# A change to a kernel

A Trainium2 kernel in raw Bass. Each change is traced through the code before it is run; then its result is given, and at the end why.

## The inputs

The reference program's inputs, by name, type and shape:

~~~text
x: float32 [32, 128, 128]
ctx_1024: float32 [32, 128, 128]
mask_BxS2_if1: int32 [32, 128]
L0_attn_W_in: float32 [128, 512]
L0_attn_conv_w: float32 [256, 1, 4]
L0_attn_conv_b: float32 [256]
L0_attn_W_x: float32 [256, 96]
L0_attn_W_dt: float32 [64, 256]
L0_attn_b_dt: float32 [256]
L0_attn_W_out: float32 [256, 128]
L0_attn_A_log: float32 [256, 16]
L0_attn_D: float32 [256]
L0_xattn_Wq: float32 [128, 128]
L0_xattn_Wk: float32 [128, 128]
L0_xattn_Wv: float32 [128, 128]
L0_xattn_Wo: float32 [128, 128]
L0_xattn_bo: float32 [128]
L0_ffn_gate_w: float32 [8, 128]
L0_ffn_w1: float32 [8, 512, 128]
L0_ffn_w2: float32 [8, 128, 512]
L0_ffn_w3: float32 [8, 512, 128]
~~~

## The kernel

This version passes the check below. Parts that the changes do not touch are left out, as marked.

~~~python
import concourse.bass as bass
from concourse import mybir
from contextlib import ExitStack
F32 = mybir.dt.float32
BF16 = mybir.dt.bfloat16
I32 = mybir.dt.int32
U32 = mybir.dt.uint32
ALU = mybir.AluOpType
ACT = mybir.ActivationFunctionType
AX = mybir.AxisListType
P = 128
B, L, D = 32, 128, 128
S = 4
G = B // S
T = S * L
DIN, NST, DTR, KCONV = 256, 16, 64, 4
H, HD = 16, 8
AHEAD = 3
E, F = 8, 512
# ... lines 20 to 30 stand in the diff
        def sb(name, shape, dt=F32):
            return ctx.enter_context(nc.sbuf_tensor(name, shape, dt))
        def sem(name):
            return ctx.enter_context(nc.semaphore(name))
        ident = sb("ident", [P, P])
# ... lines 36 to 40 left out
        w_bc = sb("w_bc", [P, 2, 3, 2 * NST])
        w_dt = sb("w_dt", [DTR, DIN])
        b_dt = sb("b_dt", [P, 2])
        w_out = sb("w_out", [P, 2, D])
        a_log = sb("a_log", [P, 2, NST])
        a_neg = sb("a_neg", [P, 2, NST])
        d_col = sb("d_col", [P, 2])
        d_diag = sb("d_diag", [P, 2, P])
        sel32 = sb("sel32", [96, 2 * NST])
        sel = sb("sel", [96, 2 * NST, P], BF16)
# ... lines 51 to 57 left out
        rope = sb("rope", [P, 4, L])
        causal = sb("causal", [P, L])
        mask_b = sb("mask_b", [P, T], I32)
# ... lines 61 to 63 left out
        eps_col = sb("eps_col", [P, 1])
        one_col = sb("one_col", [P, 1])
        iota8 = sb("iota8", [P, E])
        hot = sb("hot", [P, H])
# ... lines 68 to 74 stand in the diff
        sres = sb("sres", [P, 2, T])
        bc3 = sb("bc3", [96, T], BF16)
        bc_rest = sb("bc_rest", [96, T])
        bc_mid = sb("bc_mid", [96, T], BF16)
# ... lines 79 to 88 left out
        yg = zabs
        sx = sb("sx", [P, S, D])
        stats = sb("stats", [P, S, 6])
        mv = sb("mv", [P, S, 2])
        lnv = sb("lnv", [P, S])
        rstd = sb("rstd", [P, S])
        x1 = sb("x1", [P, S, D])
        x1b = sb("x1b", [P, S, D])
        cn = sb("cn", [P, S, D])
# ... lines 98 to 101 left out
        qk = sb("qk", [P, 2, T])
        k_heads = scan[:, 0].rearrange("p a b t -> p (a b) t")
        ao_own = scan[:, 1, 0].rearrange("p b (j q) -> p b j q", j=4)
        v = sb("v", [P, S, D])
        pad = sb("pad", [P, T])
        mbias = sb("mbias", [P, S, L], BF16)
        smax = sb("smax", [P, 2, H])
        nmax = sb("nmax", [P, 2, H])
        den = sb("den", [P, 2, H])
        prob = sb("prob", [P, 2, 4, 4, L])
        w2 = prob[:, :, :, :, :].rearrange("p a j c m -> p (a j) c m")
# ... lines 113 to 119 stand in the diff
        m8 = sb("m8", [P, S, 8])
        i8 = sb("i8", [P, S, 8], U32)
        idxf = sb("idxf", [P, S, 2])
        oh = sb("oh", [P, S, 2, E])
# ... lines 124 to 130 left out
        gsum = sb("gsum", [P, S, 2])
        gates_all = sb("gates_all", [P, B, 2])
        base = sb("base", [P, E])
        rank = sb("rank", [P, S, E])
# ... lines 135 to 148 stand in the diff
        full = u[:, 0:2, :].rearrange("p h t -> p (h t)")[:, 0:(E) * B].rearrange("p (a b) -> p a b", b=B)
# ... lines 150 to 175 stand in the diff
        pair = ctx.enter_context(nc.psum_tensor("pair", [P, 2, 512], F32))
# ... lines 177 to 184 stand in the diff
        b_ps b_sb bu_sb a_ps h_sb c_ps hc_sb y_sum yg_sb o_ps
# ... lines 186 to 194 stand in the diff
        mr = a["mask"].rearrange("(g t) -> g t", t=T)
        outr = out.rearrange("(g s) t d -> g t s d", s=S)
        block = ctx.enter_context(nc.Block())
        W_LOADS = []
        def load(dst, src):
            W_LOADS.append((dst, src))
        load(w_in[:, :], a["W_in"])
        load(conv_taps, a["conv_w"].partition_broadcast(P))
        load(conv_b[:, :], a["conv_b"])
        load(w_dtl[:, :, :], a["W_x"][:, :, 0:DTR])
        for r in range(3):
            load(w_bc[:, :, r, :], a["W_x"][:, :, DTR:DTR + 2 * NST])
        load(w_dt[:, :], a["W_dt"])
        load(b_dt[:, :], a["b_dt"])
        load(w_out[:, :, :], a["W_out"])
        load(a_log[:, :, :], a["A_log"])
        load(d_col[:, :], a["D"])
        for dst, n in ((wqT, "WqT"), (wqrT, "WqrT"), (wkT, "WkT"), (wkrT, "WkrT"), (wvT, "WvT"), (woT, "WoT")):
            load(dst[:, :], a[n])
        load(bo_b[:, :], a["bo"].partition_broadcast(P))
        load(rope[:, :, :], a["rope"])
        load(gate_wT[:, :], a["gate_wT"])
# ... lines 217 to 230 stand in the diff
            def mask_in(g):
                sp.dma_start(mask_b[:, :], mr[bass.ds(g, 1)].rearrange("a t -> (a t)").partition_broadcast(P)).then_inc(s["mask_load"], 16)
            group_in(0, cn, cr, "ctx_load")
            mask_in(0)
            for dst, src in ((w1, a["w1T"]), (w3, a["w3T"])):
                sp.dma_start(dst[:, :, :], src).then_inc(s["w13_load"], 16)
            with sp.Fori(0, G - 1) as g:
                sp.wait_ge(s["cT_ps"], g + 1)
                plain(sp)
                group_in(g + 1, cn, cr, "ctx_load")
                sp.wait_ge(s["ln_sum"], 1 + g * 2 + 1)
                plain(sp)
                group_in(g + 1, xn, xr, "x_load")
                sp.wait_ge(s["pad_sb"], 1 + g + 1)
                plain(sp)
# ... lines 246 to 276 stand in the diff
            early(pool, "pad_sb delta_sb bu_sb x2_sent")
            cs = [0]
            def link(ins):
# ... lines 280 to 286 stand in the diff
            link(g_.memset(causal[:, :], 0.0))
            link(g_.affine_select(out=causal[:, :], in_=causal[:, :], compare_op=ALU.is_ge, fill=NEG, base=0,
                                  pattern=[[-1, L]], channel_multiplier=1))
            link(g_.memset(ones_b[:, :], 1.0))
# ... lines 291 to 296 stand in the diff
            link(g_.memset(ones8[:, :], 1.0))
# ... lines 298 to 304 stand in the diff
                pool.wait_ge(s["softp"], g + 1)
                pool.wait_ge(s["a_ps"], 1 + g * 2 * NST)
                g_.tensor_tensor(delta[:, :, :], zpos[:, :, :], zabs[:, :, :], ALU.add).then_inc(s["delta_sb"], 1)
                pool.wait_ge(s["delta_sb"], 1 + g + 1)
                g_.tensor_tensor(du[:, :, :], delta[:, :, :], u[:, :, :], ALU.mult).then_inc(s["du_sb"], 1)
                pool.wait_ge(s["du_sb"], g + 1)
                plain(pool)
                for h in range(2):
                    last = g_.memset(delta[:, h, :].rearrange("p (s t) -> p s t", s=S)[:, :, 0:1], RESET)
                    last.then_inc(s["delta_set"], 1)
                for n in range(NST):
                    pool.wait_ge(s["b_sb"], 1 + g * NST + n + 1)
                    pool.wait_ge(s["h_sb"], 1 + g * 2 * NST + max(0, 2 * n - 2))
                    g_.tensor_tensor(bu[:, n % 2], du[:, :, :], b_row[:, n % (AHEAD + 1), :].unsqueeze(1).broadcast_to((P, 2, T)),
                                     ALU.mult).then_inc(s["bu_sb"], 1)
                pool.wait_ge(s["mask_load"], g * 16 + 16)
                plain(pool)
                g_.tensor_scalar(pad[:, :], mask_b[:, :], 0.0, NEG, ALU.is_equal, ALU.mult).then_inc(s["pad_sb"], 1)
                pool.wait_ge(s["pad_sb"], 1 + g + 1)
                pool.wait_ge(s["s_ps"], 1 + g * 8)
                g_.tensor_tensor(mbias[:, :, :], pad[:, :].rearrange("p (s t) -> p s t", s=S),
                                 causal[:, :].unsqueeze(1).broadcast_to((P, S, L)), ALU.add).then_inc(s["mask_sb"], 1)
                for i in (1, 0):
                    pool.wait_ge(s["rot_sb"], g * 4 + 4 - 2 * i)
                    g_.tensor_tensor(qk[:, i, :], rot[:, 2 * i, :], rot[:, 2 * i + 1, :], ALU.add).then_inc(s["qk_sb"], 1)
                pool.wait_ge(s["x1_sb"], g * S + S)
                pool.wait_ge(s["ln_sum"], 1 + g * 2)
                g_.tensor_tensor(x1b[:, :, :], x1[:, :, :], bo_b[:, :].unsqueeze(1).broadcast_to((P, S, D)), ALU.add).then_inc(s["x1b_sb"], 1)
            def scatter(g):
                pool.wait_ge(s["pos_sb"], 1 + g + 1)
                plain(pool)
                for t in range(S):
                    for k in range(2):
                        pool.indirect_dma_start(xg[:, :], bass.IndirectOffsetOnAxis(ap=pos[:, t, k:k + 1], axis=0),
                                                x2[:, t, :], None).then_inc(s["scat"], 16)
                pool.wait_ge(s["scat"], (g + 1) * 2 * S * 16)
                pool.sem_inc(s["x2_sent"], 1)
            work(0)
            with pool.Fori(1, G) as g:
# ... lines 344 to 370 stand in the diff
            def silus(m):
                nc.scalar.preload_act_table_set("silu_and_others")
                for h in range(2):
                    act.wait_ge(s["conv_ps"], m * 2 + h + 1)
                    A(u[:, h, :], bank[h], ACT.Silu, bias=conv_b[:, h:h + 1]).then_inc(s["u_sb"], 1)
                for h in range(2):
                    act.wait_ge(s["res_ps"], m * 2 + h + 1)
                    A(sres[:, h, :], bank[6 + h], ACT.Silu).then_inc(s["sres_sb"], 1)
                nc.scalar.preload_act_table_set("natural_log_exp_and_others")
# ... lines 380 to 398 left out
            def b_out(m, n):
                act.wait_ge(s["b_ps"], m * NST + n + 1)
                act.wait_ge(s["bu_sb"], 1 + m * NST + max(0, n - AHEAD))
                A(b_row[:, n % (AHEAD + 1), :], bank[n % 2], ACT.Copy).then_inc(s["b_sb"], 1)
            def decay(m, n):
                for h in range(2):
                    act.wait_ge(s["h_sb"], 1 + m * 2 * NST + max(0, 2 * n + h - 1))
# ... lines 406 to 411 left out
            def group(g, last):
                for n in range(1, NST):
# ... lines 414 to 416 left out
                def ln_scale(k):
                    act.wait_ge(s["ln_var"], g * 2 + k + 1)
                    A(lnv[:, :], mv[:, :, 1], ACT.Ln, bias=eps_col[:, :]).then_inc(s["ln_log"], 1)
                    act.wait_ge(s["ln_log"], g * 2 + k + 1)
                    A(rstd[:, :], lnv[:, :], ACT.Exp, scale=-0.5).then_inc(s["ln_rstd"], 1)
# ... lines 422 to 467 left out
                act.wait_ge(s["route"], 1 + g * ROUTER_LINKS + GAPS)
# ... lines 469 to 479 left out
            with act.Fori(0, G - 1) as g:
                group(g, False)
            group(G - 1, True)
            def x_out(j, b):
                act.wait_ge(s["xsT_ps"], 1 + j + 1)
                A(xsT[:, b, :], bank[7][:, b * P:(b + 1) * P], ACT.Copy).then_inc(s["xsT_sb"], 1)
            def silu(j, b):
                act.wait_ge(s["up_ps"], 1 + 2 * j + 1)
                A(sl[:, b, :], bank[b], ACT.Silu).then_inc(s["silu_sb"], 1)
            nc.scalar.preload_act_table_set("silu_and_others")
# ... lines 490 to 492 left out
            act.wait_ge(s["up_ps"], 1 + 2)
            x_out(2, 0)
            silu(1, 1)
            with act.Fori(0, NT // 2) as it:
                for b in range(2):
                    j = it * 2 + b
                    act.wait_ge(s["gT_ps"], j + 1)
# ... lines 500 to 505 stand in the diff
                act.wait_ge(s["f_log"], g + 1)
                A(rstd[:, :], lnv[:, :], ACT.Exp, scale=-0.5).then_inc(s["f_rstd"], 1)
        @block.vector
        def _(dve):
# ... lines 510 to 531 stand in the diff
                dve.wait_ge(s["ln_sum"], 1 + g * 2 + k + 1)
                for t in added:
                    end = v_.bn_stats(stats[:, t, :], sx[:, t, :])
                end.then_inc(s["ln_stat"], 1)
                dve.wait_ge(s["ln_stat"], g * 2 + k + 1)
                plain(dve)
                for t in range(S):
                    end = v_.bn_aggr(mv[:, t, :], stats[:, t, :])
# ... lines 540 to 546 stand in the diff
            def bc_low(m):
                dve.wait_ge(s["bc_mid_s"], m + 1)
                TT(bc3[64:96, :], bc_rest[64:96, :], bc_mid[64:96, :], ALU.subtract).then_inc(s["bc3_sb"], 1)
                v_.tensor_copy(bc3[32:64, :], bc_mid[32:64, :]).then_inc(s["bc3_sb"], 1)
            def states(m, n):
                dve.wait_ge(s["hc_sb"], 1 + m * NST + max(0, n - 1))
                for h in range(2):
                    dve.wait_ge(s["a_ps"], 1 + m * 2 * NST + 2 * n + h + 1)
                    dve.wait_ge(s["bu_sb"], 1 + m * NST + n + 1)
                    v_.tensor_tensor_scan(hst[:, n % 2, h, :], bank[6 + h], bu[:, n % 2, h, :], 0.0, ALU.mult, ALU.add).then_inc(s["h_sb"], 1)
            def group(g, last):
                def times_c(n):
                    dve.wait_ge(s["h_sb"], 1 + g * 2 * NST + 2 * n + 2)
                    dve.wait_ge(s["c_ps"], g * NST + n + 1)
                    dve.wait_ge(s["y_sum"], 1 + g * NST + max(0, n - 1))
                    TT(hc[:, n % 2], hst[:, n % 2], bank[2 + n % 2].unsqueeze(1).broadcast_to((P, 2, T)), ALU.mult).then_inc(s["hc_sb"], 1)
                for n in range(2, NST):
                    times_c(n - 2)
                    states(g, n)
                times_c(NST - 2)
                times_c(NST - 1)
                dve.wait_ge(s["y_sum"], 1 + g * NST + NST)
                dve.wait_ge(s["sres_sb"], g * 2 + 2)
                TT(yg[:, :, :], y_ps, sres[:, :, :], ALU.mult).then_inc(s["yg_sb"], 1)
                dve.wait_ge(s["o_ps"], g + 1)
                layer_norm(bank[0].rearrange("p (s d) -> p s d", s=S), xn, x1, g, 0)
                for n, i in enumerate((2, 3, 0, 1)):
                    bk = 2 + i
                    dve.wait_ge(s["proj_ps"], g * 4 + n + 1)
                    TT(rot[:, i, :].rearrange("p (s t) -> p s t", s=S), bank[bk].rearrange("p (s t) -> p s t", s=S),
                       rope[:, i, :].unsqueeze(1).broadcast_to((P, S, L)), ALU.mult).then_inc(s["rot_sb"], 1)
                dve.wait_ge(s["qk_sb"], g * 2 + 2)
                for j in range(4):
                    v_.tensor_scalar(k_heads[:, j, :], qk[:, 1, :], own[:, j:j + 1], None, ALU.mult).then_inc(s["k_heads_sb"], 1)
                def maxima(t, k):
# ... lines 582 to 584 left out
                    v_.tensor_reduce(out=smax[:, t % 2, hs], in_=sc, axis=AX.X, op=ALU.max).then_inc(s["s_max"], 1)
                    dve.wait_ge(s["s_max"], g * 8 + 2 * t + k + 1)
                    v_.tensor_scalar(nmax[:, t % 2, hs], smax[:, t % 2, hs], -1.0, None, ALU.mult).then_inc(s["s_neg"], 1)
                def normed(t, k):
# ... lines 589 to 593 left out
                    TT(pr, pr, rden[:, t % 2, hs].unsqueeze(2).broadcast_to((P, 8, L)), ALU.mult).then_inc(s["pn_sb"], 1)
                def own_heads(t):
                    dve.wait_ge(s["pv_ps"], g * 4 * S + 4 * t + 4)
                    TT(ao_own[:, t % 2], bank[t % 2].rearrange("p (j q) -> p j q", j=4), own[:, :].unsqueeze(2).broadcast_to((P, 4, L)),
                       ALU.mult).then_inc(s["ao_own_sb"], 1)
                    dve.wait_ge(s["ao_own_sb"], g * S + t + 1)
                    v_.tensor_reduce(out=aoT[:, t * L:(t + 1) * L], in_=ao_own[:, t % 2].rearrange("p j q -> p q j"), axis=AX.X,
                                     op=ALU.add).then_inc(s["aoT_sb"], 1)
# ... lines 602 to 620 left out
                TT(sx[:, 0:S - 1, :], bank[2][:, 0:(S - 1) * D].rearrange("p (s d) -> p s d", d=D), x1b[:, 0:S - 1, :], ALU.add).then_inc(s["ln_part"], 1)
                dve.wait_ge(s["ln_part"], g + 1)
                plain(dve)
                for t in range(S - 1):
                    v_.bn_stats(stats[:, t, :], sx[:, t, :])
# ... lines 626 to 628 left out
                layer_norm(bank[3].rearrange("p (s d) -> p s d", s=S), x1b, x2, g, 1, range(S - 1, S))
                c = [0]
                def step(ins, wait=True):
                    c[0] += 1
                    ins.then_inc(s["route"], 1)
                    if wait:
                        dve.wait_ge(s["route"], 1 + g * ROUTER_LINKS + c[0])
# ... lines 636 to 642 stand in the diff
                step(v_.tensor_copy(lg[:, :, :], bank[2][:, 0:S * E].rearrange("p (s e) -> p s e", s=S)))
                plain(dve)
                for t in range(S):
                    end = v_.max(m8[:, t, :], lg[:, t, :])
                step(end, False)
                step(v_.scalar_tensor_tensor(lab[:, :, :], lg[:, :, :], -1.0, lg[:, :, :], ALU.mult, ALU.max))
                plain(dve)
                for t in range(S):
                    end = v_.max_index(i8[:, t, :], m8[:, t, :], lg[:, t, :])
                step(end, False)
                mm = m8[:, :, 0:2].unsqueeze(3).broadcast_to((P, S, 2, E))
                step(TT(fac[:, :, :, :], both(lab[:, :, :]), mm, ALU.max), False)
                step(TT(gap[:, :, :, :], mm, both(lg[:, :, :]), ALU.subtract))
                assert c[0] == GAPS
                step(v_.tensor_copy(idxf[:, :, :], i8[:, :, 0:2]), False)
                step(v_.tensor_scalar(thr[:, :, :, :], fac[:, :, :, :], 0.02, None, ALU.mult))
                step(TT(oh[:, :, :, :], iota8[:, :].unsqueeze(1).unsqueeze(1).broadcast_to((P, S, 2, E)),
                        idxf[:, :, :].unsqueeze(3).broadcast_to((P, S, 2, E)), ALU.is_equal))
# ... lines 661 to 677 stand in the diff
                step(TT(gexp[:, :, :, :], gexp[:, :, :, :], keep[:, :, :, :], ALU.mult))
                step(v_.tensor_reduce(out=gsum[:, :, :], in_=gexp[:, :, :, :], axis=AX.X, op=ALU.add))
                step(v_.reciprocal(gates_all[:, bass.ds(g * S, S), :], gsum[:, :, :]))
                assert c[0] == ROUTER_LINKS
            bc_residue(0)
            bc_low(0)
            states(0, 0)
            states(0, 1)
# ... lines 686 to 694 stand in the diff
                ins.then_inc(s["table_link"], 1)
                dve.wait_ge(s["table_link"], k[0])
            N2 = NT + 8
            tlink(TT(cnt[:, :], base[:, :], erow[:, :], ALU.subtract))
# ... lines 699 to 748 stand in the diff
                dve.wait_ge(s["f_stat"], g + 1)
                plain(dve)
                for t in range(S):
                    end = v_.bn_aggr(mv[:, t, :], stats[:, t, :])
# ... lines 753 to 773 stand in the diff
                    last = TR(bank[7][:, t * L:(t + 1) * L], xn[:, t, :], ident[:, :])
                last.then_inc(s["xT_ps"], 1)
            def conv(m):
                pe.wait_ge(s["xT_sb"], m + 1)
                for h in range(2):
                    for k in range(KCONV):
                        last = MM(bank[h].rearrange("p (s t) -> p s t", s=S), w_conv[:, k, h * P:(h + 1) * P], xT[:, :, k:k + L],
# ... lines 781 to 799 left out
            def row_b(m, n):
                pe.wait_ge(s["b_sb"], 1 + m * NST + max(0, n - 1))
                MM(bank[n % 2], sel[:, n, :], bc3[:, :], start=True, stop=True).then_inc(s["b_ps"], 1)
# ... lines 803 to 808 left out
            def group(g, final):
                def row_c(n):
                    pe.wait_ge(s["hc_sb"], 1 + g * NST + max(0, n - 1))
                    MM(bank[2 + n % 2], sel[:, NST + n, :], bc3[:, :], start=True, stop=True).then_inc(s["c_ps"], 1)
                pe.wait_ge(s["pos_sb"], 1 + g)
                row_c(0)
                for n in range(NST):
                    if n + 1 < NST:
# ... lines 817 to 819 left out
                    pe.wait_ge(s["hc_sb"], 1 + g * NST + n + 1)
# ... lines 821 to 838 left out
                pe.wait_ge(s["x1_sb"], g * S + S)
# ... lines 840 to 862 left out
                def head_t(t, c):
# ... lines 864 to 866 left out
                    for j in range(4):
                        last = TR(bank[6 + c % 2][:, j * L:(j + 1) * L], prob[:, t % 2, c, j, :], ident[:, :])
# ... lines 869 to 875 left out
                def out_proj(ts, b):
                    pe.wait_ge(s["aoT_sb"], g * S + ts[-1] + 1)
                    for t in ts:
                        last = MM(bank[b][:, t * D:(t + 1) * D], aoT[:, t * L:(t + 1) * L], woT[:, :], start=True, stop=True)
# ... lines 880 to 908 left out
                    head_v(t, 3)
                out_proj((S - 1,), 3)
                if not final:
# ... lines 912 to 918 stand in the diff
                    last = MM(bank[2][:, t * E:(t + 1) * E], x2T[:, t * L:(t + 1) * L], gate_wT[:, :], start=True, stop=True)
                last.then_inc(s["lg_ps"], 1)
                if not final:
                    for n in range(2, AHEAD + 1):
                        row_b(g + 1, n)
                pe.wait_ge(s["route"], 1 + g * ROUTER_LINKS + CHOSEN)
# ... lines 925 to 942 left out
            with pe.Fori(0, G - 1) as g:
                group(g, False)
            group(G - 1, True)
# ... lines 946 to 952 stand in the diff
                MM(bank[b], xsT[:, b, :], w1[:, bass.ds(e, 1), :].rearrange("p a f -> p (a f)"), start=True, stop=True).then_inc(s["up_ps"], 1)
                MM(bank[2 + b], xsT[:, b, :], w3[:, bass.ds(e, 1), :].rearrange("p a f -> p (a f)"), start=True, stop=True).then_inc(s["up_ps"], 1)
            def gated_t(j, b):
                pe.wait_ge(s["gate_sb"], 1 + j + 1)
                for c in range(FC):
                    last = TR(bank[4 + b][:, c * P:(c + 1) * P], gg[:, b, c * P:(c + 1) * P], ident[:, :])
                last.then_inc(s["gT_ps"], 1)
            def down(j, b):
                e = pe.value_load(table[0:1, 0, bass.ds(j, 1)], min_val=0, max_val=E - 1)
                pe.wait_ge(s["gT_sb"], j + 1)
                pe.wait_ge(s["y_sb"], 1 + j)
                for c in range(FC):
                    last = MM(bank[6][:, b * P:(b + 1) * P], gT[:, b, c, :], w2[:, bass.ds(e, 1), c, :].rearrange("p a d -> p (a d)"),
                              start=(c == 0), stop=(c == FC - 1))
                last.then_inc(s["y_ps_s"], 1)
            pe.wait_ge(s["table_sb"], 1)
# ... lines 969 to 976 left out
            with pe.Fori(0, NT // 4) as it:
                for b in range(4):
                    j = it * 4 + b
                    rows_t(j + 3, 1 - b % 2, it + (b + 3) // 4, (b + 3) % 4)
# ... lines 981 to 983 left out
def kernel(**inputs):
# ... lines 985 to 994 left out
    ang = (np.arange(L, dtype=np.float32)[:, None] * theta[None, :]).astype(np.float32)
    cos = np.repeat(np.tile(np.cos(ang).T, (H, 1)), 2, axis=0)
# ... lines 997 to 1017 left out
~~~

## The check

Each version is built for the chip and then run in the instruction-level simulator with its race detector on. The run must end, and the outputs must be finite and agree with the reference within bounds. A version can fail by a data race, a semaphore race, a deadlock, NaN or inf, wrong values, a read of memory that it has not written, or a refusal by the build. The simulator fills memory that was never written with NaN and refuses most reads of bytes that still belong to an earlier tile. The race detector takes semaphore waits and drains, with what follows from them, as order. Queue order serves between TensorE's matmuls and transposes, except in the row-tile case below; on another engine it does not order a compute instruction's write after an earlier compute instruction's read, whatever the distance. It also counts as data races, when nothing orders them, two engines on one PSUM bank and 32-partition quadrant, reads included; two matmuls from different row tiles of one tiling mode into one bank and quadrant; and two Pool instructions in which different Q7 cores both read or both write the same 16 partitions, the cores being counted from each operand's start partition. A wait on an engine's compute instruction covers its earlier compute instructions. Most reads of SBUF or PSUM bytes last written under another tensor's name are refused, padding included.

## Change 1, to the kernel above

~~~diff
--- before.py
+++ after.py
@@ -20,11 +20,12 @@
 FC = F // P
 STRIDE = B * L + P
 NT = (2 * B * L + E * (P - 1)) // P + 1
-NT += -NT % 4
+NT += -NT % 8
+ROW = D + 2
 EPS = 1e-5
 NEG = -1e30
 RESET = 1e25
-ROUTER_LINKS, GAPS, CHOSEN = 21, 7, 11
+ROUTER_LINKS, GAPS, CHOSEN = 24, 7, 11
 def build(nc, a, out):
     ctx = ExitStack()
     with ctx:
@@ -68,7 +69,8 @@
         own = sb("own", [P, 4])
         tri = sb("tri", [P, P], BF16)
         ones_b = sb("ones_b", [P, P], BF16)
-        zrow = sb("zrow", [P, D])
+        zrow = sb("zrow", [P, ROW])
+        tok2 = sb("tok2", [P, S])
         xn = sb("xn", [P, S, D])
         xT = sb("xT", [P, S, KCONV - 1 + L])
         u = sb("u", [P, 2, T])
@@ -113,7 +115,7 @@
         pT = sb("pT", [P, 2, 4, L])
         rden = sb("rden", [P, 2, H])
         aoT = sb("aoT", [P, T])
-        x2 = sb("x2", [P, S, D])
+        x2 = sb("x2", [P, S, ROW])
         x2_all = sb("x2_all", [P, B, D])
         x2T = sb("x2T", [P, T])
         lg = sb("lg", [P, S, E])
@@ -135,14 +137,7 @@
         prk = sb("prk", [P, S, 2, E])
         posf = sb("posf", [P, S, 2])
         pos = sb("pos", [P, S, 2], I32)
-        posf_all = sb("posf_all", [P, B, 2])
-        idxf_all = sb("idxf_all", [P, B, 2])
-        shift = sb("shift", [P, E])
-        part = sb("part", [P, B, 2])
-        pos_all = sb("pos_all", [P, B, 2], I32)
-        tail_f = sb("tail_f", [P, E])
         tail_i = sb("tail_i", [P, E], I32)
-        pcol = sb("pcol", [P, 1])
         erow = sb("erow", [P, E])
         cnt = sb("cnt", [P, E])
         k128 = sb("k128", [P, B])
@@ -150,26 +145,27 @@
         ntile = sb("ntile", [P, E])
         ones8 = sb("ones8", [P, E])
         cum = sb("cum", [P, E])
-        lastt = sb("lastt", [1, 1])
-        jrow = sb("jrow", [1, NT + 8])
-        jc = sb("jc", [1, NT + 8])
-        ind = sres[0:1, 0:2, :].rearrange("p h t -> p (h t)")[:, 0:(NT + 8) * E].rearrange("p (a b) -> p a b", b=E)
-        jump = sb("jump", [1, E])
-        wsum = yg[0:1, 0:2, :].rearrange("p h t -> p (h t)")[:, 0:(NT + 8) * E].rearrange("p (a b) -> p a b", b=E)
-        t_e = sb("t_e", [1, NT + 8])
-        t_row = sb("t_row", [1, NT + 8])
-        t_tmp = sb("t_tmp", [1, NT + 8])
-        table = sb("table", [1, 2, NT + 8], I32)
-        xs = qk[:, 0, :].rearrange("p (b d) -> p b d", b=4)
-        xsT = qk[:, 1, 0:2 * P].rearrange("p (b n) -> p b n", b=2)
+        jrow = sb("jrow", [P, NT + 8])
+        ind = sres[:, 0:2, :].rearrange("p h t -> p (h t)")[:, 0:(NT + 8) * E].rearrange("p (a b) -> p a b", b=E)
+        jump = sb("jump", [P, E])
+        wsum = yg[:, 0:2, :].rearrange("p h t -> p (h t)")[:, 0:(NT + 8) * E].rearrange("p (a b) -> p a b", b=E)
+        t_e = sb("t_e", [P, NT + 8])
+        t_row = sb("t_row", [P, NT + 8])
+        j128 = sb("j128", [P, NT + 8])
+        table = sb("table", [P, 2, NT + 8], I32)
+        free = qk[:, :, :].rearrange("p i t -> p (i t)")
+        xs = free[:, 0:4 * ROW].rearrange("p (b d) -> p b d", b=4)
+        xsT = free[:, 4 * ROW:4 * ROW + 2 * P].rearrange("p (b n) -> p b n", b=2)
         sl = zabs
         gg = zpos
         gT = delta[:, :, :].rearrange("p b (c n) -> p b c n", c=FC)
-        ys = aoT[:, 0:2 * D].rearrange("p (b d) -> p b d", b=2)
-        idx = sb("idx", [P, 2, 2 * S], I32)
+        ys = aoT[:, 0:4 * D].rearrange("p (b d) -> p b d", b=4)
+        spare = sb("spare", [P, 8])
+        place = sb("place", [P, 8])
+        dest = sb("dest", [P, 8], I32)
         yk = [x[:, :, :].rearrange("p k (s d) -> p (k s) d", s=S) for x in (du, u)]
         acc = sx
-        fin = x1
+        fin = (x1, x1b)
         bank = [ctx.enter_context(nc.psum_tensor(f"bank{i}", [P, 512], F32)) for i in (0, 1)]
         quad = ctx.enter_context(nc.psum_tensor("quad", [P, 4, 512], F32))
         bank += [quad[:, i] for i in range(4)]
@@ -177,8 +173,9 @@
         bank += [pair[:, i] for i in range(2)]
         bank = [b if i > 1 else b[:, :] for i, b in enumerate(bank)]
         y_ps = quad[:, 2:4]
-        xg = nc.dram_tensor("xg", (E * STRIDE, D), F32, kind="Internal").ap()
-        yl = nc.dram_tensor("yl", (NT * P, D), F32, kind="Internal").ap()
+        xg = nc.dram_tensor("xg", (E * STRIDE + P, ROW), F32, kind="Internal").ap()
+        y2 = nc.dram_tensor("y2", (2 * B * L + (NT + 1) * P, D), F32, kind="Internal").ap()
+        y2r = y2[0:2 * B * L, :].rearrange("(g s t k) d -> g t s (k d)", s=S, t=L, k=2)
         names = """passed w_load w13_load pool_const dve_const act_const
         x_load ctx_load mask_load w2_load xT_ps xT_sb conv_ps res_ps u_sb sres_sb bc_ps dtl_ps bc_hi bc_res1 bc_mid_s bc3_sb dtl_sb
         z_ps zabs_sb zexp_sb softp delta_sb du_sb delta_set
@@ -186,9 +183,9 @@
         ln_sum ln_stat ln_var ln_log ln_rstd x1_sb x1b_sb ln_part x1T_ps x1T_sb cT_ps cT_sb proj_ps v_ps v_sb rot_sb qk_sb k_heads_sb
         pad_sb mask_sb s_ps s_max s_neg p_sb rden_sb pn_sb pT_ps pT_sb pv_ps ao_own_sb aoT_sb wo_ps
         x2_sb x2T_ps x2T_sb lg_ps route gexp_sb rank_ps pos_sb scat x2_sent
-        tail tail_scat table_sb table_link
-        xs_load0 xs_load1 xs_load2 xs_load3 xsT_ps xsT_sb up_ps silu_sb gate_sb gT_ps gT_sb y_ps_s y_sb y_store0 y_store1
-        idx_sb gath0 gath1 acc_s f_sum f_stat f_var f_log f_rstd fin_sb fin_store""".split()
+        tail tail_store table_sb table_link
+        xs_load0 xs_load1 xs_load2 xs_load3 xsT_ps xsT_sb up_ps silu_sb gate_sb gT_ps gT_sb y_ps_s y_sb place_sb dest_sb y_out0 y_out1 y_out2 y_out3
+        yk_load0 yk_load1 acc_s f_sum f_stat f_var f_log f_rstd fin_sb fin_store0 fin_store1""".split()
         s = {n: sem(n) for n in names}
         xr = a["x"].rearrange("(g s) t d -> g t s d", s=S)
         cr = a["ctx_1024"].rearrange("(g s) t d -> g t s d", s=S)
@@ -217,14 +214,14 @@
         NW = len(W_LOADS)
         def early(eng, which):
             for n in which.split():
-                eng.sem_inc(s[n], 16 if n in ("y_store0", "y_store1", "fin_store") else 1)
+                eng.sem_inc(s[n], 16 if n in ("fin_store0", "fin_store1") else 1)
         def plain(eng):
             eng.sem_inc(s["passed"], 1)
         @block.sync
         def _(sp):
-            early(sp, "y_store0 y_store1 fin_store")
+            early(sp, "fin_store0 fin_store1")
             sp.dma_start(xn[:, :, :], xr[0]).then_inc(s["x_load"], 16)
-            for dst, src in W_LOADS:
+            for dst, src in W_LOADS[::2]:
                 sp.dma_start(dst, src).then_inc(s["w_load"], 16)
             def group_in(g, dst, src, count):
                 sp.dma_start(dst[:, :, :], src[bass.ds(g, 1)].rearrange("g t s d -> (g t) s d")).then_inc(s[count], 16)
@@ -246,31 +243,49 @@
                 mask_in(g + 1)
             sp.wait_ge(s["pv_ps"], G * 4 * S)
             sp.dma_start(w2, a["w2T"]).then_inc(s["w2_load"], 16)
+            sp.wait_ge(s["tail"], 1)
+            for e in range(E):
+                r = sp.value_load(tail_i[0:1, e:e + 1], min_val=0, max_val=E * STRIDE - P)
+                sp.dma_start(xg[bass.ds(r, P), :], zrow[:, :]).then_inc(s["tail_store"], 16)
+            sp.dma_start(xg[E * STRIDE:, :], zrow[:, :]).then_inc(s["tail_store"], 16)
             sp.wait_ge(s["table_sb"], 1)
             sp.wait_ge(s["scat"], G * 2 * S * 16)
-            sp.wait_ge(s["tail_scat"], E * 16)
+            sp.wait_ge(s["tail_store"], (E + 1) * 16)
             def rows_in(j, b):
-                r = sp.value_load(table[0:1, 1, bass.ds(j, 1)], min_val=0, max_val=E * STRIDE - P)
+                r = sp.value_load(table[0:1, 1, bass.ds(j, 1)], min_val=0, max_val=E * STRIDE)
                 sp.dma_start(xs[:, b, :], xg[bass.ds(r, P), :]).then_inc(s[f"xs_load{b}"], 16)
             for j in range(4):
                 rows_in(j, j)
             for j in range(3):
                 sp.wait_ge(s["xsT_ps"], 1 + j + 1)
+                sp.wait_ge(s["dest_sb"], j + 1)
                 rows_in(j + 4, j)
             with sp.Fori(0, NT // 4) as it:
                 for b in range(4):
                     j = it * 4 + b
                     sp.wait_ge(s["xsT_ps"], 1 + j + 4)
                     plain(sp)
+                    sp.wait_ge(s["dest_sb"], j + 4)
+                    plain(sp)
                     rows_in(j + 7, (b + 3) % 4)
-                    sp.wait_ge(s["y_sb"], 1 + j + 1)
+            def results_in(g, b):
+                sp.dma_start(yk[b].rearrange("p (s k) d -> p s (k d)", k=2), y2r[bass.ds(g, 1)].rearrange("g t s d -> (g t) s d")).then_inc(s[f"yk_load{b}"], 16)
+            def store(g, b):
+                sp.wait_ge(s["fin_sb"], g * S + S)
+                if not isinstance(g, int):
                     plain(sp)
-                    sp.dma_start(yl[bass.ds(j * P, P), :], ys[:, b % 2, :]).then_inc(s[f"y_store{b % 2}"], 16)
-            with sp.Fori(0, G) as g:
-                sp.wait_ge(s["fin_sb"], g * S + S)
-                plain(sp)
-                sp.dma_start(outr[bass.ds(g, 1)].rearrange("g t s d -> (g t) s d"), fin[:, :, :]).then_inc(s["fin_store"], 16)
-            sp.wait_ge(s["fin_store"], 16 + 16 * G)
+                sp.dma_start(outr[bass.ds(g, 1)].rearrange("g t s d -> (g t) s d"), fin[b][:, :, :]).then_inc(s[f"fin_store{b}"], 16)
+            for b in range(4):
+                sp.wait_ge(s[f"y_out{b}"], NT // 4 * 16)
+            results_in(0, 0)
+            results_in(1, 1)
+            with sp.Fori(0, G // 2 - 1) as it:
+                for b in range(2):
+                    store(2 * it + b, b)
+                    results_in(2 * it + b + 2, b)
+            for b in range(2):
+                store(G - 2 + b, b)
+                sp.wait_ge(s[f"fin_store{b}"], 16 + 16 * (G // 2))
         @block.gpsimd
         def _(pool):
             g_ = nc.gpsimd
@@ -280,7 +295,6 @@
                 cs[0] += 1
                 ins.then_inc(s["pool_const"], 1)
                 pool.wait_ge(s["pool_const"], cs[0])
-            pool.wait_ge(s["w_load"], 16 * NW)
             link(g_.memset(ident[:, :], 0.0))
             link(g_.affine_select(out=ident[:, :], in_=ident[:, :], compare_op=ALU.not_equal, fill=1.0, base=0,
                                   pattern=[[-1, P]], channel_multiplier=1))
@@ -291,6 +305,8 @@
             link(g_.affine_select(out=tri[:, :], in_=ones_b[:, :], compare_op=ALU.is_gt, fill=0.0, base=0,
                                   pattern=[[1, P]], channel_multiplier=-1))
             link(g_.memset(zrow[:, :], 0.0))
+            link(g_.iota(zrow[:, D:D + 1], pattern=[[1, 1]], base=2 * B * L, channel_multiplier=1, allow_small_or_imprecise_dtypes=True))
+            link(g_.memset(zrow[:, D + 1:D + 2], -1.0))
             link(g_.memset(xT[:, :, :], 0.0))
             link(g_.memset(eps_col[:, :], EPS))
             link(g_.memset(one_col[:, :], 1.0))
@@ -298,7 +314,7 @@
             link(g_.iota(iota8[:, :], pattern=[[1, E]], base=0, channel_multiplier=0, allow_small_or_imprecise_dtypes=True))
             link(g_.iota(base[:, :], pattern=[[STRIDE, E]], base=0, channel_multiplier=0, allow_small_or_imprecise_dtypes=True))
             link(g_.iota(erow[:, :], pattern=[[STRIDE, E]], base=0, channel_multiplier=0, allow_small_or_imprecise_dtypes=True))
-            link(g_.iota(pcol[:, :], pattern=[[1, 1]], base=0, channel_multiplier=1, allow_small_or_imprecise_dtypes=True))
+            link(g_.iota(tok2[:, :], pattern=[[2 * L, S]], base=0, channel_multiplier=2, allow_small_or_imprecise_dtypes=True))
             link(g_.iota(k128[:, :], pattern=[[P, B]], base=0, channel_multiplier=0, allow_small_or_imprecise_dtypes=True))
             link(g_.iota(jrow[:, :], pattern=[[1, NT + 8]], base=0, channel_multiplier=0, allow_small_or_imprecise_dtypes=True))
             def work(g):
@@ -344,27 +360,22 @@
                 work(g)
                 scatter(g - 1)
             scatter(G - 1)
-            pool.wait_ge(s["tail"], 2)
-            for e in range(E):
-                pool.indirect_dma_start(xg[:, :], bass.IndirectOffsetOnAxis(ap=tail_i[:, e:e + 1], axis=0),
-                                        zrow[:, :], None).then_inc(s["tail_scat"], 16)
-            for b in range(2):
-                pool.wait_ge(s[f"y_store{b}"], 16 + NT // 2 * 16)
-            with pool.Fori(0, G // 2) as it:
-                for b in range(2):
-                    pool.wait_ge(s["idx_sb"], 2 * it + b + 1)
+            with pool.Fori(0, NT // 8) as it:
+                for b in range(8):
+                    pool.wait_ge(s["y_sb"], 1 + it * 8 + b + 1)
                     plain(pool)
-                    for i in range(2 * S):
-                        pool.indirect_dma_start(yk[b][:, i, :], None, yl[:, :],
-                                                bass.IndirectOffsetOnAxis(ap=idx[:, b, i:i + 1], axis=0)).then_inc(s[f"gath{b}"], 16)
+                    pool.indirect_dma_start(y2[:, :], bass.IndirectOffsetOnAxis(ap=dest[:, b:b + 1], axis=0),
+                                            ys[:, b % 4, :], None).then_inc(s[f"y_out{b % 4}"], 16)
         @block.scalar
         def _(act):
             A = nc.scalar.activation
             early(act, "a_ps b_sb")
+            for dst, src in W_LOADS[1::2]:
+                act.dma_start(dst, src).then_inc(s["w_load"], 16)
             act.wait_ge(s["w_load"], 16 * NW)
-            act.wait_ge(s["pool_const"], 17)
+            act.wait_ge(s["pool_const"], 19)
             A(a_neg[:, :, :], a_log[:, :, :], ACT.Exp).then_inc(s["act_const"], 1)
-            act.wait_ge(s["dve_const"], 9)
+            act.wait_ge(s["dve_const"], 8)
             def x_in(m):
                 act.wait_ge(s["xT_ps"], m + 1)
                 A(xT[:, :, KCONV - 1:], bank[7].rearrange("p (s t) -> p s t", s=S), ACT.Copy).then_inc(s["xT_sb"], 1)
@@ -500,6 +511,7 @@
                     A(gT[:, b], bank[4 + b].rearrange("p (c n) -> p c n", c=FC), ACT.Copy).then_inc(s["gT_sb"], 1)
                     x_out(j + 3, 1 - b)
                     silu(j + 2, b)
+            nc.scalar.preload_act_table_set("natural_log_exp_and_others")
             with act.Fori(0, G) as g:
                 act.wait_ge(s["f_var"], g + 1)
                 A(lnv[:, :], mv[:, :, 1], ACT.Ln, bias=eps_col[:, :]).then_inc(s["f_log"], 1)
@@ -510,22 +522,21 @@
             v_ = nc.vector
             TT = v_.tensor_tensor
             early(dve, "ln_sum h_sb hc_sb acc_s route pos_sb gate_sb y_sb")
-            dve.wait_ge(s["w_load"], 16 * NW)
-            dve.wait_ge(s["pool_const"], 17)
+            dve.wait_ge(s["pool_const"], 19)
             v_.tensor_copy(identb[:, :], ident[:, :]).then_inc(s["dve_const"], 1)
             v_.tensor_reduce(out=hot[:, :], in_=ident[:, :].rearrange("p (h d) -> p h d", h=H), axis=AX.X, op=ALU.add).then_inc(s["dve_const"], 1)
+            v_.tensor_reduce(out=sel32[:, :], in_=ident[0:96, 0:96].rearrange("p (r j) -> p j r", r=3), axis=AX.X, op=ALU.add).then_inc(s["dve_const"], 1)
+            dve.wait_ge(s["dve_const"], 3)
+            v_.tensor_reduce(out=own[:, :], in_=hot[:, :].rearrange("p (c j) -> p j c", c=4), axis=AX.X, op=ALU.add).then_inc(s["dve_const"], 1)
+            v_.tensor_copy(sel[:, :, :], sel32[:, :].unsqueeze(2).broadcast_to((96, 2 * NST, P))).then_inc(s["dve_const"], 1)
+            dve.wait_ge(s["w_load"], 16 * NW)
             TT(w_conv[:, :, :], conv_taps, w_in[:, 0:DIN].unsqueeze(1).broadcast_to((P, KCONV, DIN)), ALU.mult).then_inc(s["dve_const"], 1)
             for h in range(2):
                 last = v_.tensor_scalar(d_diag[:, h, :], ident[:, :], d_col[:, h:h + 1], None, ALU.mult)
             last.then_inc(s["dve_const"], 1)
-            v_.tensor_reduce(out=sel32[:, :], in_=ident[0:96, 0:96].rearrange("p (r j) -> p j r", r=3), axis=AX.X, op=ALU.add).then_inc(s["dve_const"], 1)
-            dve.wait_ge(s["dve_const"], 5)
-            v_.tensor_reduce(out=own[:, :], in_=hot[:, :].rearrange("p (c j) -> p j c", c=4), axis=AX.X, op=ALU.add).then_inc(s["dve_const"], 1)
-            v_.tensor_copy(sel[:, :, :], sel32[:, :].unsqueeze(2).broadcast_to((96, 2 * NST, P))).then_inc(s["dve_const"], 1)
             dve.wait_ge(s["act_const"], 1)
             v_.tensor_scalar(a_neg[:, :, :], a_neg[:, :, :], -1.0, None, ALU.mult).then_inc(s["dve_const"], 1)
-            v_.tensor_scalar(jump[:, :], erow[0:1, :], 1.0, None, ALU.mult).then_inc(s["dve_const"], 1)
-            dve.wait_ge(s["dve_const"], 9)
+            dve.wait_ge(s["dve_const"], 8)
             def layer_norm(src, res, dst, g, k, added=range(S)):
                 r = slice(added[0], S)
                 TT(sx[:, r, :], src[:, r, :], res[:, r, :], ALU.add).then_inc(s["ln_sum"], 1)
@@ -540,7 +551,7 @@
                 end.then_inc(s["ln_var"], 1)
                 dve.wait_ge(s["ln_rstd"], g * 2 + k + 1)
                 for t in range(S):
-                    v_.tensor_scalar(dst[:, t, :], sx[:, t, :], mv[:, t, 0:1], rstd[:, t:t + 1], ALU.subtract, ALU.mult).then_inc(s[("x1_sb", "x2_sb")[k]], 1)
+                    v_.tensor_scalar(dst[:, t, 0:D], sx[:, t, :], mv[:, t, 0:1], rstd[:, t:t + 1], ALU.subtract, ALU.mult).then_inc(s[("x1_sb", "x2_sb")[k]], 1)
             def bc_residue(m):
                 dve.wait_ge(s["bc_hi"], m + 1)
                 TT(bc_rest[:, :], bank[0][0:96, :], bc3[:, :], ALU.subtract).then_inc(s["bc_res1"], 1)
@@ -636,7 +647,7 @@
                 def both(x):
                     return x.unsqueeze(2).broadcast_to((P, S, 2, E))
                 dve.wait_ge(s["x2_sb"], g * S + S)
-                step(v_.tensor_copy(x2_all[:, bass.ds(g * S, S), :], x2[:, :, :]), False)
+                step(v_.tensor_copy(x2_all[:, bass.ds(g * S, S), :], x2[:, :, 0:D]), False)
                 if not last:
                     states(g + 1, 0)
                 dve.wait_ge(s["lg_ps"], g + 1)
@@ -661,17 +672,18 @@
                 step(TT(ohb[:, :, :], oh[:, :, 0, :], oh[:, :, 1, :], ALU.add), False)
                 assert c[0] == CHOSEN
                 step(TT(keep[:, :, :, :], thr[:, :, :, :], gap[:, :, :, :], ALU.is_ge))
+                step(v_.tensor_copy(x2[:, :, D], tok2[:, :]), False)
+                step(v_.tensor_copy(x2[:, :, D + 1], idxf[:, :, 1]), False)
                 dve.wait_ge(s["rank_ps"], g + 1)
                 rk = bank[2][:, 2 * S * E:(3 * S + 1) * E].rearrange("p (s e) -> p s e", e=E)
                 step(TT(rank[:, :, :], rk[:, 0:S, :], base[:, :].unsqueeze(1).broadcast_to((P, S, E)), ALU.add))
                 step(TT(base[:, :], base[:, :], rk[:, S, :], ALU.add), False)
                 step(TT(prk[:, :, :, :], both(rank[:, :, :]), oh[:, :, :, :], ALU.mult))
                 step(v_.tensor_reduce(out=posf[:, :, :], in_=prk[:, :, :, :], axis=AX.X, op=ALU.add))
-                v_.tensor_copy(posf_all[:, bass.ds(g * S, S), :], posf[:, :, :])
-                v_.tensor_copy(idxf_all[:, bass.ds(g * S, S), :], idxf[:, :, :])
                 v_.tensor_copy(pos[:, :, :], posf[:, :, :]).then_inc(s["pos_sb"], 1)
                 if not last:
                     states(g + 1, 1)
+                step(v_.tensor_scalar(tok2[:, :], tok2[:, :], float(2 * S * L), None, ALU.add), False)
                 step(TT(keep[:, :, 1, :], keep[:, :, 1, :], oh[:, :, 0, :], ALU.is_gt), False)
                 dve.wait_ge(s["gexp_sb"], g + 1)
                 step(v_.tensor_scalar(gexp[:, :, :, :], gexp[:, :, :, :], 1.0, None, ALU.min))
@@ -686,9 +698,7 @@
             with dve.Fori(0, G - 1) as g:
                 group(g, False)
             group(G - 1, True)
-            v_.tensor_scalar(tail_f[:, :], base[:, :], pcol[:, 0:1], None, ALU.add).then_inc(s["tail"], 1)
-            dve.wait_ge(s["tail"], 1)
-            v_.tensor_copy(tail_i[:, :], tail_f[:, :]).then_inc(s["tail"], 1)
+            v_.tensor_copy(tail_i[:, :], base[:, :]).then_inc(s["tail"], 1)
             k = [0]
             def tlink(ins):
                 k[0] += 1
@@ -699,50 +709,54 @@
             tlink(TT(full[:, :, :], cnt[:, :].unsqueeze(2).broadcast_to((P, E, B)), k128[:, :].unsqueeze(1).broadcast_to((P, E, B)), ALU.is_gt))
             tlink(v_.tensor_reduce(out=ntile[:, :], in_=full[:, :, :], axis=AX.X, op=ALU.add))
             tlink(v_.tensor_tensor_scan(cum[:, :], ones8[:, :], ntile[:, :], 0.0, ALU.mult, ALU.add))
-            tlink(v_.tensor_scalar(lastt[:, :], cum[0:1, E - 1:E], -1.0, None, ALU.add))
-            tlink(v_.tensor_scalar(jc[:, :], jrow[:, :], lastt[:, 0:1], None, ALU.min))
-            tlink(TT(ind[:, :, :], jc[:, :].unsqueeze(2).broadcast_to((1, N2, E)), cum[0:1, :].unsqueeze(1).broadcast_to((1, N2, E)), ALU.is_ge))
+            tlink(TT(ind[:, :, :], jrow[:, :].unsqueeze(2).broadcast_to((P, N2, E)), cum[:, :].unsqueeze(1).broadcast_to((P, N2, E)), ALU.is_ge))
             tlink(v_.tensor_reduce(out=t_e[:, :], in_=ind[:, :, :], axis=AX.X, op=ALU.add))
-            tlink(v_.tensor_scalar(jump[:, :], ntile[0:1, :], float(-P), float(STRIDE), ALU.mult, ALU.add))
-            tlink(TT(wsum[:, :, :], ind[:, :, :], jump[:, :].unsqueeze(1).broadcast_to((1, N2, E)), ALU.mult))
+            tlink(v_.tensor_scalar(jump[:, :], ntile[:, :], float(-P), float(STRIDE), ALU.mult, ALU.add))
+            tlink(TT(wsum[:, :, :], ind[:, :, :], jump[:, :].unsqueeze(1).broadcast_to((P, N2, E)), ALU.mult))
             tlink(v_.tensor_reduce(out=t_row[:, :], in_=wsum[:, :, :], axis=AX.X, op=ALU.add))
-            tlink(v_.tensor_scalar(t_tmp[:, :], jc[:, :], float(P), None, ALU.mult))
-            tlink(TT(t_row[:, :], t_row[:, :], t_tmp[:, :], ALU.add))
+            tlink(v_.tensor_scalar(j128[:, :], jrow[:, :], float(P), None, ALU.mult))
+            tlink(TT(t_row[:, :], t_row[:, :], j128[:, :], ALU.add))
+            tlink(v_.tensor_scalar(t_row[:, :], t_row[:, :], float(E * STRIDE), None, ALU.min))
+            tlink(v_.tensor_scalar(t_e[:, :], t_e[:, :], float(E - 1), None, ALU.min))
             tlink(v_.tensor_copy(table[:, 0, :], t_e[:, :]))
             v_.tensor_copy(table[:, 1, :], t_row[:, :]).then_inc(s["table_sb"], 1)
-            tlink(TT(shift[:, :], cum[:, :], ntile[:, :], ALU.subtract))
-            tlink(v_.tensor_scalar(shift[:, :], shift[:, :], float(P), None, ALU.mult))
-            tlink(TT(shift[:, :], shift[:, :], erow[:, :], ALU.subtract))
-            for e in range(E):
-                tlink(v_.tensor_scalar(part[:, :, :], idxf_all[:, :, :], float(e), shift[:, e:e + 1], ALU.is_equal, ALU.mult))
-                tlink(TT(posf_all[:, :, :], posf_all[:, :, :], part[:, :, :], ALU.add))
-            tlink(v_.tensor_copy(pos_all[:, :, :], posf_all[:, :, :]))
             def gate(j, b):
                 dve.wait_ge(s["up_ps"], 1 + 2 * j + 2)
                 dve.wait_ge(s["silu_sb"], j + 1)
                 TT(gg[:, b, :], sl[:, b, :], bank[2 + b], ALU.mult).then_inc(s["gate_sb"], 1)
+            def destinations(j, load, turn, slot):
+                dve.wait_ge(s[f"xs_load{load}"], turn * 16 + 16)
+                second = xs[:, load, D + 1:D + 2]
+                v_.tensor_scalar(spare[:, slot:slot + 1], second, 0.0, j128[:, bass.ds(j, 1)], ALU.is_lt, ALU.mult)
+                v_.scalar_tensor_tensor(place[:, slot:slot + 1], second, t_e[:, bass.ds(j, 1)], xs[:, load, D:D + 1],
+                                        ALU.is_equal, ALU.add).then_inc(s["place_sb"], 1)
+                dve.wait_ge(s["place_sb"], j + 1)
+                TT(dest[:, slot:slot + 1], spare[:, slot:slot + 1], place[:, slot:slot + 1], ALU.add).then_inc(s["dest_sb"], 1)
+            def eight_tiles(it):
+                for b in range(8):
+                    j = it * 8 + b
+                    gate(j + 2, b % 2)
+                    dve.wait_ge(s["y_ps_s"], j + 1)
+                    if not (isinstance(it, int) and b < 4):
+                        dve.wait_ge(s[f"y_out{b % 4}"], (2 * it + b // 4) * 16)
+                    v_.tensor_copy(ys[:, b % 4, :], bank[6][:, b % 2 * P:(b % 2 + 1) * P]).then_inc(s["y_sb"], 1)
+                    destinations(j + 3, (b + 3) % 4, 2 * it + (b + 3) // 4, (b + 3) % 8)
+            for j in range(3):
+                destinations(j, j, 0, j)
             gate(0, 0)
             gate(1, 1)
-            with dve.Fori(0, NT // 2) as it:
-                for b in range(2):
-                    j = it * 2 + b
-                    gate(j + 2, b)
-                    dve.wait_ge(s["y_ps_s"], j + 1)
-                    dve.wait_ge(s[f"y_store{b}"], 16 + it * 16)
-                    v_.tensor_copy(ys[:, b, :], bank[6][:, b * P:(b + 1) * P]).then_inc(s["y_sb"], 1)
-            def indices(g, b):
-                v_.tensor_copy(idx[:, b, :].rearrange("p (s k) -> p s k", s=S), pos_all[:, bass.ds(g * S, S), :]).then_inc(s["idx_sb"], 1)
-            def combine(g, b, turn, more):
-                if more:
-                    indices(g + 1, 1 - b)
-                dve.wait_ge(s[f"gath{b}"], (turn + 1) * 2 * S * 16)
+            eight_tiles(0)
+            with dve.Fori(1, NT // 8) as it:
+                eight_tiles(it)
+            def combine(g, b, turn):
+                dve.wait_ge(s[f"yk_load{b}"], (turn + 1) * 16)
                 for k in range(2):
                     for t in range(S):
                         src = x2_all[:, bass.ds(g * S + t, 1), :].rearrange("p a d -> p (a d)") if k == 0 else acc[:, t, :]
                         v_.scalar_tensor_tensor(acc[:, t, :], yk[b][:, 2 * t + k, :],
                                                 gates_all[:, bass.ds(g * S + t, 1), k], src, ALU.mult, ALU.add).then_inc(s["acc_s"], 1)
                     dve.wait_ge(s["acc_s"], 1 + g * 2 * S + (k + 1) * S)
-                dve.wait_ge(s["fin_store"], 16 + g * 16)
+                dve.wait_ge(s[f"fin_store{b}"], 16 + turn * 16)
                 for t in range(S):
                     end = v_.bn_stats(stats[:, t, :], acc[:, t, :])
                 end.then_inc(s["f_stat"], 1)
@@ -753,21 +767,18 @@
                 end.then_inc(s["f_var"], 1)
                 dve.wait_ge(s["f_rstd"], g + 1)
                 for t in range(S):
-                    v_.tensor_scalar(fin[:, t, :], acc[:, t, :], mv[:, t, 0:1], rstd[:, t:t + 1], ALU.subtract, ALU.mult).then_inc(s["fin_sb"], 1)
+                    v_.tensor_scalar(fin[b][:, t, :], acc[:, t, :], mv[:, t, 0:1], rstd[:, t:t + 1], ALU.subtract, ALU.mult).then_inc(s["fin_sb"], 1)
                 dve.wait_ge(s["fin_sb"], g * S + S)
-            indices(0, 0)
-            with dve.Fori(0, G // 2 - 1) as it:
+            with dve.Fori(0, G // 2) as it:
                 for b in range(2):
-                    combine(2 * it + b, b, it, True)
-            combine(G - 2, 0, G // 2 - 1, True)
-            combine(G - 1, 1, G // 2 - 1, False)
+                    combine(2 * it + b, b, it)
         @block.tensor
         def _(pe):
             MM = nc.tensor.matmul
             TR = nc.tensor.transpose
             early(pe, "s_ps xsT_ps up_ps y_sum")
             pe.wait_ge(s["w_load"], 16 * NW)
-            pe.wait_ge(s["dve_const"], 9)
+            pe.wait_ge(s["dve_const"], 8)
             def x_t(m):
                 pe.wait_ge(s["x_load"], m * 16 + 16)
                 for t in range(S):
@@ -912,7 +923,7 @@
                     scan_start(g + 1)
                 pe.wait_ge(s["x2_sb"], g * S + S)
                 for t in range(S):
-                    last = TR(bank[3][:, t * L:(t + 1) * L], x2[:, t, :], ident[:, :])
+                    last = TR(bank[3][:, t * L:(t + 1) * L], x2[:, t, 0:D], ident[:, :])
                 last.then_inc(s["x2T_ps"], 1)
                 pe.wait_ge(s["x2T_sb"], g + 1)
                 for t in range(S):
@@ -946,7 +957,7 @@
             def rows_t(j, b, turn, load):
                 pe.wait_ge(s[f"xs_load{load}"], turn * 16 + 16)
                 pe.wait_ge(s["xsT_sb"], j)
-                TR(bank[7][:, b * P:(b + 1) * P], xs[:, load, :], ident[:, :]).then_inc(s["xsT_ps"], 1)
+                TR(bank[7][:, b * P:(b + 1) * P], xs[:, load, 0:D], ident[:, :]).then_inc(s["xsT_ps"], 1)
             def up(j, b):
                 e = pe.value_load(table[0:1, 0, bass.ds(j, 1)], min_val=0, max_val=E - 1)
                 pe.wait_ge(s["xsT_sb"], j + 1)
~~~

### Trace

1. The diff in order.
   - `NT += -NT % 8`, `ROW = D + 2`, `ROUTER_LINKS` 21 to 24.
   - `zrow` and `x2` widen to `ROW`; `tok2` is new.
   - `posf_all`, `idxf_all`, `pos_all`, `shift`, `part`, `pcol`, `idx` go.
   - The table arithmetic moves from one partition to 128; `j128` is new.
   - `xs` and `xsT` are recut from `qk`; `ys` has four slots in `aoT`; `spare`, `place`, `dest` are new; `fin = (x1, x1b)`.
   - `xg` gains P rows and two columns; `y2` replaces `yl`.
   - Semaphores `tail_store`, `place_sb`, `dest_sb`, `y_out0..3`, `yk_load0/1`, `fin_store0/1`.
   - SP: half the weight loads, tail stores, result loads, stores. Pool: no `w_load` wait, scatter of `ys`.
   - ACT: other weight loads, one table preload. DVE: constants reordered, extra row columns, `destinations`, `eight_tiles`, shorter `combine`. PE: slices 0:D.

2. Constants. Pool adds two links (iota and memset on `zrow`) and swaps `pcol` for `tok2`: 17 + 2 = 19, as waited. DVE: identb, hot, sel32 make 3, matching `dve.wait_ge(s["dve_const"], 3)` before `own` and `sel` (5); w_conv 6, d_diag 7, a_neg 8. ACT needs `w_load` for `act_const`, DVE needs `act_const` for its eighth, and only then does ACT wait for 8. No cycle.

3. Weight loads. `W_LOADS[::2]` and `[1::2]` cover all NW, and every wait is the full 16*NW, so partial counts cannot pass it. Does Pool now read `bo_b` too early? It waits on `x1_sb` at g*S+S; DVE passed 16*NW before any `x1_sb`. Ordered.

4. Router count. New steps: two copies into `x2`, one add on `tok2`; 21 + 3 = 24, all after `CHOSEN` at 11. `tok2` is read by the unwaited copy, then overwritten later. Between them `step(TT(rank...))` waits on its own increment, which covers the earlier copy. The write is ordered after the read.

5. `x2[:, :, D]` and `D + 1` are written before `pos_sb`, on which the scatter waits. PE's reads of `x2` precede `lg_ps`, already waited on. The `x2_sent` wait before `x2` is rewritten is in left-out lines.

6. Row values. `tok2` = 2*(s*128 + p), plus 1024 per group: it equals row (g s t k) of `y2` with k = 0. Adding `second == t_e` gives k = 1. Maximum 8191, exact in fp32.

7. Table. NT: (8192 + 1016)//128 + 1 = 72, already a multiple of 8; NT + 8 = 80, and 80*8 = 640 fits the 1024 columns of `sres` and `yg`. For j in expert e, `t_row` = e*4224 + 128*(j - cum[e-1]). Past the last tile it is at least 33792 and is clipped to 33792, where `xg[E * STRIDE:, :]` is stored. Are all partitions of `zabs` free? PE's reads of `yg` precede `o_ps`, which DVE waited on; ACT's `sl` write follows `up_ps`, and PE starts the tiles after `table_sb`, after `wsum` is read.

8. Tail stores. `tail_i` row 0 holds base, at most 7*4224 + 4096 = 33664 = E*STRIDE - P, the bound given. SP waits for `tail`, so `zrow` is complete through DVE's wait of 19. The last scatter may still be in flight: can it meet the tail stores? It writes rows below base; the tail writes [base, base+128). Disjoint by address. The eight scatters of one group likewise write one array unordered. `rows_in` waits for scat and (E+1)*16 of tail_store.

9. Destinations. Padding rows: `spare` = 128j, `place` = 8192 + p', so dest = 8192 + 128j + p', unique per tile. Largest scattered is 8192 + 71*128 + 127 = 17407, below 17536 rows. Operands are SBUF [P, 1] fp32 scalars and an int32 output. `spare` has no increment, but the wait on `place_sb` follows a later instruction, covering it.

10. Slots of `xs`. 4*130 = 520 columns, `xsT` 520:776, inside 1024. Destination j+3 reads load (b+3)%4 at turn 2it+(b+3)//4. At j=0: tile 3, load 3, 16. At j=5: tile 8, load 0, turn 2, 48. At j=71: tile 74, load 2, turn 8*2+2 = 18, 304. SP rewrites that slot only after `xsT_ps` 1+j+4 and `dest_sb` j+4; at j=71 that is 75, reached by destination 74. Column index 78 stays below 80.

11. `ys` and `dest`. The wait on `y_out{b % 4}` at (2it + b//4)*16 means tile j-4 is done. j=4: 16 on y_out0. j=71: 17*16 on y_out3. `dest` slot for tile j+3 was tile j-5's, waited on one tile earlier: tile 8's slot 0 is written at j=5, and tile 0 was waited on at j=4. One DMA at a time per `y_out`. Pool's `y_sb` wait of 1+j+1 follows `dest` for tile j, written three tiles before.

12. Could this chain hang? SP's rows_in(j+7) waits for destination j+3, in DVE's trip j. That trip needs gate(j+2), down(j) and y_out of tile j-4; none needs rows beyond j+6. PE first needs tile j+7 in trip j+4. Progress holds.

13. Results. SP waits 18*16 on each y_out: 72/4 = 18. Every one of 8192 rows has one writer. `yk[b]` gets [128, 4, 256], and index 2t+k matches. It is reloaded after fin_sb g*S+S, past DVE's reads, and each `yk_load` has one transfer open.

14. Output. `fin_store{b}` starts at 16, DVE waits 16 + 16*turn, SP ends at 16 + 64 = 80; four stores each (0,2,4,6 and 1,3,5,7). `x1b` was last read by DVE in `sx` sums with waits since. `acc` is rewritten for the next group only after the wait on `fin_sb`.

15. ACT's added preload precedes Ln and Exp. The Trainium skill page "ScalarE: Activation LUTs" says a function outside the active set yields wrong results; the named set holds exp and ln. Space shrinks: the four [P, B, 2] buffers removed exceed the additions.

16. Weighing. No count, slot or order was found broken. The riskiest access is the tail store beside the last scatter into `xg`, closed by disjoint rows from `tail_i`; next is reuse of `dest`, closed by the `y_out` wait. A pass is forecast, with some doubt about how coarsely an indirect write is judged.

Verdict before the run: it passes the check (chance of passing: 77 in 100).

### Result

The version passed the check.

## Why change 1 passed

A near version failed with a data race:

~~~text
RaceCondition: Single-core race (core 0)
WRITE(y2) without proper synchronization with prior op WRITE(y2) that updates y_out3 to 272, but this WRITE only waited on y_out3 >= 256. Both are SDMA packets (numbered per (queue, engine) ring, over the whole run, in the order their producers registered them): prior is packet #131 on SWDGE queue 0 (qPoolDynamic) engine 0; current is packet #132 on SWDGE queue 0 (qPoolDynamic) engine 0: same ring (engine 0), but no packet from #131 up to (not including) #132 carries DMB or WB, and a bit on the later packet itself orders nothing before it. Remedy: DMB or WB on the earlier packet (or one betwee [cut]
[cut]
~~~

From that version to this one (the hunks that bear on the fault; 6 others are left out):

~~~diff
--- before.py
+++ after.py
@@ -185,5 +185,5 @@
         x2_sb x2T_ps x2T_sb lg_ps route gexp_sb rank_ps pos_sb scat x2_sent
         tail tail_store table_sb table_link
-        xs_load0 xs_load1 xs_load2 xs_load3 xsT_ps xsT_sb up_ps silu_sb gate_sb gT_ps gT_sb y_ps_s y_sb dest_sb y_out0 y_out1 y_out2 y_out3
+        xs_load0 xs_load1 xs_load2 xs_load3 xsT_ps xsT_sb up_ps silu_sb gate_sb gT_ps gT_sb y_ps_s y_sb place_sb dest_sb y_out0 y_out1 y_out2 y_out3
         yk_load0 yk_load1 acc_s f_sum f_stat f_var f_log f_rstd fin_sb fin_store0 fin_store1""".split()
         s = {n: sem(n) for n in names}
@@ -248,9 +248,10 @@
                 r = sp.value_load(tail_i[0:1, e:e + 1], min_val=0, max_val=E * STRIDE - P)
                 sp.dma_start(xg[bass.ds(r, P), :], zrow[:, :]).then_inc(s["tail_store"], 16)
+            sp.dma_start(xg[E * STRIDE:, :], zrow[:, :]).then_inc(s["tail_store"], 16)
             sp.wait_ge(s["table_sb"], 1)
             sp.wait_ge(s["scat"], G * 2 * S * 16)
-            sp.wait_ge(s["tail_store"], E * 16)
+            sp.wait_ge(s["tail_store"], (E + 1) * 16)
             def rows_in(j, b):
-                r = sp.value_load(table[0:1, 1, bass.ds(j, 1)], min_val=0, max_val=E * STRIDE - P)
+                r = sp.value_load(table[0:1, 1, bass.ds(j, 1)], min_val=0, max_val=E * STRIDE)
                 sp.dma_start(xs[:, b, :], xg[bass.ds(r, P), :]).then_inc(s[f"xs_load{b}"], 16)
             for j in range(4):
@@ -726,6 +727,10 @@
             def destinations(j, load, turn, slot):
                 dve.wait_ge(s[f"xs_load{load}"], turn * 16 + 16)
-                v_.scalar_tensor_tensor(dest[:, slot:slot + 1], xs[:, load, D + 1:D + 2], t_e[:, bass.ds(j, 1)], xs[:, load, D:D + 1],
-                                        ALU.is_equal, ALU.add).then_inc(s["dest_sb"], 1)
+                second = xs[:, load, D + 1:D + 2]
+                v_.tensor_scalar(spare[:, slot:slot + 1], second, 0.0, j128[:, bass.ds(j, 1)], ALU.is_lt, ALU.mult)
+                v_.scalar_tensor_tensor(place[:, slot:slot + 1], second, t_e[:, bass.ds(j, 1)], xs[:, load, D:D + 1],
+                                        ALU.is_equal, ALU.add).then_inc(s["place_sb"], 1)
+                dve.wait_ge(s["place_sb"], j + 1)
+                TT(dest[:, slot:slot + 1], spare[:, slot:slot + 1], place[:, slot:slot + 1], ALU.add).then_inc(s["dest_sb"], 1)
             def eight_tiles(it):
                 for b in range(8):
~~~

The easiest place to break is `pool.indirect_dma_start(y2[:, :], ...)`. Up to four tiles' scatters are in flight, because DVE only waits for tile j-4's `y_out`, so rows of nearby tiles must differ.

The code ensures it. `zrow` carries 8192 + p and -1. `spare` adds `j128` where `second` is below 0, giving 8192 + 128j + p. Tiles past the last are clipped to row 33792, the extra block of such rows.

The near version took a destination from the row's own two columns and the tile's `t_e`, with no `j128` term to set one tile's padding rows apart from another's. Its `rows_in` was bounded by `E * STRIDE - P` and it stored no extra block, so surplus tiles had no padding rows of their own to read. Nothing then kept padding rows or surplus tiles from naming destinations that another tile names; its `zrow` contents and table clipping are not printed. Its message fits: `y_out3` reaching 272 is the 17th scatter there, tile 67. DVE's trip for tile 67 waited for `y_out3` at 256, so tiles 68 to 70 are issued with no wait on 272. The current write is likely tile 68, since the packets are #131 and #132. Which shared row collided is not printed.

The deciding rule is the message's, and the DMA page agrees: two DMA writes of the same row are not ordered by being on one engine, and there no completion wait came between them. The page also warns against one indirect DMA repeating a destination.

On a chip. No chip run of this version is shown, and a pass in the simulator leaves that open.

The trace in hindsight. The forecast was right. Step 9 decided it, with step 7's clip to 33792 and step 11's window of four tiles. Recounted: NT 72, bound 33664, largest row 17407 under 17536, `y_out` total 288, table column 78 under 80. Step 16 ranked the tail store beside the last scatter first; the near run puts the risk in destinations shared between tiles, which step 9 had closed. The result settles the closing doubt about how coarsely an indirect write is judged, for this checker: disjoint rows passed. The reuse of `x2` in step 5 rested on left-out lines.

To carry over. When a scatter keeps several tiles in flight, list the destinations of padding rows and surplus tiles as well as real rows, and check that any two scatters without a completion wait between them, and any one scatter alone, name distinct rows.
